# A change to a kernel

A Trainium2 kernel in raw Bass. Each change is traced through the code before it is run; then its result is given, and at the end why.

## The inputs

From the reference program:

~~~python
kernel_name = 'mk_conv_preact_d2_conv_nhwc128_r4_c935c3'
~~~

The reference program's inputs, by name, type and shape:

~~~text
x: float32 [16, 32, 32, 32]
L0_conv_ln_w: float32 [32]
L0_conv_ln_b: float32 [32]
L0_conv_Wq: float32 [32, 128]
L0_conv_Wk: float32 [32, 128]
L0_conv_Wv: float32 [32, 128]
L0_conv_Wg: float32 [32, 128]
L0_conv_bg: float32 [128]
L0_conv_Wo: float32 [128, 32]
L0_conv_bo: float32 [32]
L1_conv_alpha_in: float32 [1]
L1_conv_beta_in: float32 [1]
L1_conv_W_la: float32 [32, 32]
L1_conv_b_la: float32 [32]
L1_conv_W_ga: float32 [32, 32]
L1_conv_b_ga: float32 [32]
L1_conv_W_lb: float32 [32, 32]
L1_conv_b_lb: float32 [32]
L1_conv_W_gb: float32 [32, 32]
L1_conv_b_gb: float32 [32]
L1_conv_alpha_o: float32 [1]
L1_conv_beta_o: float32 [1]
L1_conv_W_go: float32 [32, 32]
L1_conv_b_go: float32 [32]
L1_conv_W_lo: float32 [32, 32]
L1_conv_b_lo: float32 [32]
~~~

## The kernel

This version passes the check below. Parts that the changes do not touch are left out, as marked.

~~~python
import concourse.bass as bass
from concourse import mybir
from contextlib import ExitStack
f32 = mybir.dt.float32
f16 = mybir.dt.float16
bf16 = mybir.dt.bfloat16
ACT = mybir.ActivationFunctionType
ALU = mybir.AluOpType
AX = mybir.AxisListType
N, L, D, H, C = 16, 32, 32, 8, 16
A2, A4 = 4, 8
SB = 4
NS = L // SB
QS = SB * A4
COLS = QS * N
HP = H // 2
EPS = 1e-5
HI, LO = 0, 1
def build(nc, x, ln_w, ln_b, Wq, Wk, Wv, Wg, bg, Wo, bo, al_in, be_in, W_la, b_la, W_ga, b_ga,
          W_lb, b_lb, W_gb, b_gb, al_o, be_o, W_go, b_go, W_lo, b_lo, out):
    ctx = ExitStack()
    with ctx:
        def sb(name, shape, dt=f32):
            return ctx.enter_context(nc.sbuf_tensor(name, shape, dt))
        sem_names = {}
        def sem(name):
            s = ctx.enter_context(nc.semaphore(name))
            sem_names[name] = s
            return s
# ... lines 30 to 37 left out
        Z = sb("Z", [128, 2, A4, A2, D, SB, 2], f16)
        t_sb = sb("t_sb", [128, 2, QS, H, N], f16)
        S_sb = sb("S_sb", [128, QS, A2, N])
        PP = sb("PP", [128, 2, QS, 128], f16)
        P2 = PP[:, 0].rearrange("p q (k m) -> p q k m", k=2)
        PT = PP[:, 1]
        u_sb = sb("u_sb", [128, H, QS, N])
        th = sb("th", [128, 2, HP, COLS])
        og = sb("og", [128, HP, COLS])
        sums = sb("sums", [128, QS * A2])
        rden = sb("rden", [128, QS * A2])
# ... lines 49 to 63 left out
        Wv_bd = sb("Wv_bd", [128, H, A2, C])
        wo_in = sb("wo_in", [128, HP, D])
        a2mask = sb("a2mask", [128, A2])
        Wo_h = sb("Wo_h", [128, HP, A2, D])
        bg_in = sb("bg_in", [128, HP])
        bg_h = sb("bg_h", [128, HP])
        w_bc = sb("w_bc", [128, D])
        b_bc = sb("b_bc", [128, D])
# ... lines 72 to 116 left out
        x1_nfb = xT[:, :].rearrange("p (b f n) -> p b n f", f=A4, n=N)
        k_sb = og[:, :, :].rearrange("p h c -> p (h c)")
        kT = th[:, :, :, :].rearrange("p k h c -> p (k h c)")
        tg = Z[:, :, :, :, :, :, :].rearrange("p r f e d b k -> p (r f e d b k)").bitcast(f32)
        x2 = tg[:, 4096:8192]
        tg = tg[:, 0:4096]
        half_n = lambda v, u: v[:, L // 2 * (u % 2):L // 2 * (u % 2) + L // 2, 4 * (u // 2):4 * (u // 2) + 4]
        unit = lambda v, u: half_n(v.rearrange("p (b n f) -> p b n f", n=N, f=A4), u).rearrange("p b n f -> p b (n f)")
        kT_bnf = kT.rearrange("p (f n b) -> p b n f", f=A4, n=N)
        bank_lo = lambda u: PS[(7, 0, 3, 4, 5, 6, 7, 0)[UNITS.index(u)]]
        out_tok = u_sb[:, :, :, :].rearrange("p h q i -> p (h q i)").rearrange("p (a b d) -> p a b d", a=A2, b=L)
        zn_dram = nc.dram_tensor("zn_dram", [N, A4, NS, A2, D * SB * 2], f16, kind="Internal").ap()
        k_dram = nc.dram_tensor("k_dram", [D, A4, A2, N * L], f32, kind="Internal").ap()
        PS = [ctx.enter_context(nc.psum_tensor(f"PS{i}", [128, 512], f32)) for i in range(8)]
# ... lines 131 to 171 left out
        s_max = sem("s_max")
        s_sub = sem("s_sub")
        s_exp = sem("s_exp")
        p_sum = sem("p_sum")
        p_rec = sem("p_rec")
        p_nrm = sem("p_nrm")
        p_hi = sem("p_hi")
        p_lo = sem("p_lo")
        pt_mm = sem("pt_mm")
        pt_ok = [sem("pt_ok0"), sem("pt_ok1")]
        u_mm = sem("u_mm")
        u_ok = sem("u_ok")
        o_mm = sem("o_mm")
        o_ok = sem("o_ok")
        w_mm = sem("w_mm")
        x1_ok = sem("x1_ok")
        x1_sq = sem("x1_sq")
        x1_st = sem("x1_st")
        g2_ok = sem("g2_ok")
        g2_mm = sem("g2_mm")
        bbd_z = sem("bbd_z")
        z1_m = [sem("z1_m0"), sem("z1_m1")]
        z1_h = sem("z1_h")
        z1_l = [sem("z1_l0"), sem("z1_l1")]
        pj_mm = sem("pj_mm")
        pj_th = sem("pj_th")
        pj_ok = sem("pj_ok")
        bbd_ld = [sem("bbd_ld0"), sem("bbd_ld1")]
        k_mm = sem("k_mm")
        k_cp = sem("k_cp")
        k_sq = sem("k_sq")
        k_st = [sem("k_st0"), sem("k_st1")]
        kT_ld = [sem(f"kT_ld{g}") for g in range(4)]
        go_mm = sem("go_mm")
        go_th = sem("go_th")
        k_ok = sem("k_ok")
        ks_mm = sem("ks_mm")
        lo_mm = sem("lo_mm")
        lo_s = sem("lo_s")
        lo_g = sem("lo_g")
        x2_ok = [sem("x2_ok0"), sem("x2_ok1")]
        x2_mm = sem("x2_mm")
        x2_cp = [sem("x2_cp0"), sem("x2_cp1")]
        out_st = sem("out_st")
        LZ, LV = 7, 4
        LOOPS = (NS - 4) // 2
        UNITS = (0, 2, 4, 1, 3, 5, 6, 7)
        POOL_UNITS = (0, 2, 1, 3)
        NZ_MASKS, NZ_Z = 15, 3
        WTS, WTS2 = 16 * 11, 16 * 16
        def bcast(ap, axis, n):
            v = ap.unsqueeze(axis)
            return v.to_broadcast([n if i == axis else s for i, s in enumerate(v.shape)])
        def wait_zn(engine, j):
            if isinstance(j, int) and j == 0:
                engine.wait_ge(ln_0, LZ)
            else:
                engine.wait_ge(ln_z, LZ * j)
        block = ctx.enter_context(nc.Block())
        x_src = x.rearrange("n (f e) b c -> (n f) e (b c)", e=A2)
        out_dst = out.rearrange("n (f e) b c -> (n f) e (b c)", e=A2)
        def sp_store(sp, j, par):
            wait_zn(sp, j)
            sp.dma_start(zn_dram.rearrange("n f s e m -> (n f) s (e m)")[:, bass.ds(j, 1)],
                         zn_tok[:, par].rearrange("p e d b k -> p (e d b k)").unsqueeze(1)).then_inc(zn_st[par], 16)
        def sp_period(sp, j, par, half, last=False):
            sp.wait_ge(zT_ok, j + 1)
            if isinstance(j, int) and j in (1, 2):
                sp.wait_ge(s_mm, 4 * j)
            for e in range(A2):
                rows = slice(D * e, D * e + D)
                sp.dma_start(zbd[rows, e], znT[rows]).then_inc(zbd_ld, 16)
            if not last:
                sp_store(sp, j + 1, 1 - par)
            else:
                sp.wait_ge(u_mm, 8 * (j - 1))
            sp.wait_ge(zn_st[par], 16 * (half + 1))
            for copy in range(2):
                for e in range(A2):
                    r0 = 64 * copy + N * e
                    sp.dma_start(Z[r0:r0 + N, par, :, e].rearrange("p f d b k -> p f (d b k)"),
                                 zn_dram[:, :, bass.ds(j, 1), e].rearrange("n f s m -> n (f s) m")
                                 ).then_inc(Z_ld[par], 16)
        @block.sync
        def _(sp):
            for e in range(A2):
                sp.dma_start(x_tok[:, e].rearrange("p b d -> p (b d)"), x_src[:, e]).then_inc(x_in[e], 16)
            for k, w in enumerate((Wq, Wk)):
                sp.dma_start(wq_in[:, k], w).then_inc(wts_in, 16)
            sp.dma_start(wg_in[:, :, :].rearrange("p h c -> p (h c)"),
                         Wg.unsqueeze(0).to_broadcast([A2, D, H * C])).then_inc(wts_in, 16)
            sp.dma_start(wv_in[:, :, :].rearrange("p h c -> p (h c)"),
                         Wv.unsqueeze(0).to_broadcast([A2, D, H * C])).then_inc(wts_in, 16)
            sp.dma_start(w_bc[:, :], ln_w.partition_broadcast(128)).then_inc(wts_in, 16)
            sp.dma_start(b_bc[:, :], ln_b.partition_broadcast(128)).then_inc(wts_in, 16)
            for r in range(2):
                rows = slice(64 * r, 64 * r + 64)
                sp.dma_start(wo_in[rows].rearrange("p k d -> p (k d)"),
                             Wo[r].unsqueeze(0).to_broadcast([A2, C, HP * D])).then_inc(wts_in, 16)
                sp.dma_start(bg_in[rows], bg[r].unsqueeze(0).to_broadcast([A2, C, HP])).then_inc(wts_in, 16)
            sp.dma_start(bo_col[:, :], bo.unsqueeze(0).to_broadcast([A2, D]).unsqueeze(2)).then_inc(wts_in, 16)
            for m, w in enumerate((W_ga, W_gb, W_la, W_lb)):
                sp.dma_start(w1_in[D * m:D * m + D], w.unsqueeze(1).to_broadcast([D, A2, D])).then_inc(wts2_in, 16)
            for m, w in enumerate((W_go, W_lo)):
                sp.dma_start(w2_in[D * m:D * m + D], w.unsqueeze(1).to_broadcast([D, A2, D])).then_inc(wts2_in, 16)
            sp.wait_ge(zeros_w, 1)
            for m, b in enumerate((b_ga, b_gb, b_la, b_lb)):
                sp.dma_start(b1_in[0:65:32, m // 2, m % 2], b.partition_broadcast(3)).then_inc(wts2_in, 16)
            for k, b in ((Bgo, b_go), (Blo, b_lo)):
                sp.dma_start(col[:, k:k + 1], b.unsqueeze(0).to_broadcast([A2, D]).unsqueeze(2)).then_inc(wts2_in, 16)
            for k, v in ((Ain, al_in), (Bin, be_in), (Aout, al_o), (Bout, be_o)):
                sp.dma_start(col[:, k:k + 1], v.partition_broadcast(128)).then_inc(wts2_in, 16)
            sp.wait_ge(zeros_z, NZ_MASKS + NZ_Z)
            sp_store(sp, 0, 0)
            for j in range(3):
                sp_period(sp, j, j % 2, j // 2)
            with sp.Fori(0, LOOPS) as it:
                for i in range(2):
                    sp_period(sp, 2 * it + 3 + i, 1 - i, it + 1 + i)
            sp_period(sp, NS - 1, 1, NS // 2 - 1, last=True)
            def bbd_load(g):
                sp.wait_ge(pj_ok, 16 * (g + 1))
                if g == 0:
                    sp.wait_ge(bbd_z, 2)
                if g >= 2:
                    sp.wait_ge(k_mm, 2 * (g - 1))
                for n in range(4):
                    rows = slice(L * n, L * n + L)
                    sp.dma_start(bbd[g % 2][rows, n].rearrange("p j c -> p (j c)"),
                                 b_buf[g % 2][rows].rearrange("p j c -> p (j c)")).then_inc(bbd_ld[g % 2], 16)
            def k_move(g):
                parts = 2 if g == 3 else 1
                cs = D // parts
                for h in range(parts):
                    sp.wait_ge(k_cp, 2 * g + (h + 1) * 2 // parts)
                    src = k_sb.rearrange("p (s c m) -> p s c m", s=2, c=8)[:, g % 2, 8 // parts * h:8 // parts * (h + 1)]
                    dst = k_dram[cs * h:cs * (h + 1), :, :, 128 * g:128 * g + 128]
                    sp.dma_start(dst.rearrange("(c8 c4) f e m -> c4 (f e) c8 m", c4=4)
                                 .rearrange("c4 i c8 m -> (c4 i) c8 m"), src).then_inc(k_st[h], 16)
                for h in range(parts):
                    sp.wait_ge(k_st[h], 16 * (g + 1) if h == 0 else 16)
                    for e in range(A2):
                        rows = slice(D * e + cs * h, D * e + cs * (h + 1))
                        sp.dma_start(kT.rearrange("p (f m) -> p f m", f=A4)[rows, :, 128 * g:128 * g + 128],
                                     k_dram[cs * h:cs * (h + 1), :, e, 128 * g:128 * g + 128]).then_inc(kT_ld[g], 16)
            bbd_load(0)
            bbd_load(1)
            k_move(0)
            bbd_load(2)
            k_move(1)
            bbd_load(3)
            k_move(2)
            k_move(3)
            for i, n in ((0, 2), (2, 2), (4, 2), (6, 1), (7, 1)):
                for m in range(i, i + n):
                    sp.wait_ge(x2_cp[m % 2], m // 2 + 1)
                sp.dma_start(out_dst[:, :, SB * D * i:SB * D * (i + n)],
                             out_tok[:, :, SB * i:SB * (i + n)].rearrange("p e b d -> p e (b d)")).then_inc(out_st, 16)
            sp.wait_ge(out_st, 16 * 5)
        def pool_ln_front(pool, j, par):
            z = zc[:, par].rearrange("p e b d -> p e (b d)").rearrange("p e (b d) -> p e b d", d=D)
            if not isinstance(j, int) or j >= 2:
                wait_zn(pool, j - 2)
            nc.gpsimd.tensor_tensor(z, x_tok[:, :, bass.ds(j * SB, SB), :],
                                    bcast(bcast(gn_r[:, :], 1, SB), 1, A2), ALU.mult).then_inc(ln_z, 1)
            pool.wait_ge(ln_z, LZ * (j - 1) + 1)
            zf = zc[:, par].rearrange("p e b d -> p (e b) d")
            nc.gpsimd.tensor_tensor(zf, zf, bcast(gn_sh[:, :], 1, A2 * SB), ALU.add).then_inc(ln_z, 1)
        def pool_ln_back(pool, j, par):
            zf = zc[:, par].rearrange("p e b d -> p (e b) d")
            pool.wait_ge(ln_v, LV * (j + 1))
            nc.gpsimd.tensor_tensor(ln_rs[:, par], ln_ve[:, par], minus_half[:, 0:A2 * SB], ALU.pow).then_inc(ln_z, 1)
            pool.wait_ge(ln_z, LZ * (j - 1) + 3)
            nc.gpsimd.tensor_tensor(zf, zf, bcast(ln_rs[:, par], 2, D), ALU.mult).then_inc(ln_z, 1)
            pool.wait_ge(ln_z, LZ * (j - 1) + 4)
            nc.gpsimd.tensor_tensor(zf, zf, bcast(w_bc[:, :], 1, A2 * SB), ALU.mult).then_inc(ln_z, 1)
            pool.wait_ge(ln_z, LZ * (j - 1) + 5)
            nc.gpsimd.tensor_tensor(zf, zf, bcast(b_bc[:, :], 1, A2 * SB), ALU.add).then_inc(ln_z, 1)
        def pool_ln_low(pool, j, par):
            pool.wait_ge(ln_a, j + 1)
            hl = zn_tok[:, par].rearrange("p e d b k -> p e b d k")
            nc.gpsimd.tensor_tensor(hl[:, :, :, :, LO], zc[:, par], hl[:, :, :, :, HI], ALU.subtract).then_inc(ln_z, 1)
        def pool_norm(pool, m, ks):
            pool.wait_ge(p_rec, 2 * m + ks[0] // 2 + 1)
            for k in ks:
                P = S_sb[:, 8 * k:8 * k + 8].rearrange("p q a n -> p (q a) n")
                nc.gpsimd.tensor_tensor(P, P, bcast(rden[:, 32 * k:32 * k + 32], 2, N), ALU.mult).then_inc(p_nrm, 1)
        def p_low(engine, ops, m, ks):
            for k in ks:
                P = S_sb[:, 8 * k:8 * k + 8].rearrange("p q a n -> p q (a n)")
                engine.wait_ge(p_hi, 4 * m + k + 1)
                ops.tensor_tensor(P2[:, 8 * k:8 * k + 8, LO], P, P2[:, 8 * k:8 * k + 8, HI],
                                  ALU.subtract).then_inc(p_lo, 1)
        def pool_sqx(pool, s):
            pool.wait_ge(x1_ok, s + 1)
            v = xT[:, bass.ds(s * COLS, COLS)]
            nc.gpsimd.tensor_tensor(sqx[:, :], v, v, ALU.mult).then_inc(x1_sq, 1)
        def pool_period(pool, j, par, tail=True, LN=True, stats=True):
# ... lines 370 to 380 left out
            if tail and not (isinstance(j, int) and j == 1):
                p_low(pool, nc.gpsimd, j - 1, (0, 1, 2, 3))
        def z1_norm(engine, ops, g, done):
            for n in range(4 * g, 4 * g + 4):
                ops.tensor_scalar(z1f[g % 2][:, :, n % 4], xT[:, :].rearrange("p (b f n) -> p f b n", f=A4, n=N)[:, :, :, n],
                                  g2[:, 10, n:n + 1], g2[:, 11, n:n + 1], ALU.mult, ALU.add).then_inc(done, 1)
        def z1_low(engine, ops, g, done):
            halves = 2 if g == 0 else 1
            for k in range(halves):
                fs = slice(A4 // halves * k, A4 // halves * (k + 1))
                engine.wait_ge(z1_h, g + k + 1 + (g > 0))
                ops.tensor_tensor(z1[LO][:, fs, 4 * g:4 * g + 4], z1f[g % 2][:, fs], z1[HI][:, fs, 4 * g:4 * g + 4],
                                  ALU.subtract).then_inc(done, 1)
        def pool_clear2():
            zeros = lambda v: nc.gpsimd.memset(v, 0.0)
            zeros(B1[:, :, :, :, :].rearrange("p k e m d -> p (k e m d)").bitcast(f32))
            zeros(W1_bd[:, :, :, :, :, :].rearrange("p l k e m d -> p (l k e m d)").bitcast(f32))
            zeros(Wgo_bd[:, :, :, :].rearrange("p l e d -> p (l e d)").bitcast(f32))
            zeros(Wlo_bd[:, :, :].rearrange("p e d -> p (e d)"))
            nc.gpsimd.memset(ones_bf[:, :], 1.0)
            nc.gpsimd.memset(ones_col[:, :], 1.0)
            nc.gpsimd.memset(allsum[:, 0], 1.0 / (A2 * N * D))
            nc.gpsimd.memset(allsum[:, 1], 1.0 / (N * L * L * D)).then_inc(zeros_w2, 1)
        @block.gpsimd
        def _(pool):
            nc.gpsimd.memset(minus_half[:, :], -0.5).then_inc(zeros_z, 1)
            seq = seqsum[:, :].rearrange("p (n f) -> p n f", f=A4)
            chn = chsum[:, :].rearrange("p (e c) -> p e c", c=D)
            nc.gpsimd.memset(ident[:, :], 0.0).then_inc(zeros_z, 1)
            nc.gpsimd.memset(seqsum[:, :], 1.0 / (L * L)).then_inc(zeros_z, 1)
            nc.gpsimd.memset(headmask[:, :], 1.0).then_inc(zeros_z, 1)
            nc.gpsimd.memset(chsum[:, :], 0.0).then_inc(zeros_z, 1)
            pool.wait_ge(zeros_z, 5)
            nc.gpsimd.affine_select(out=ident[:, :], in_=ident[:, :], compare_op=ALU.not_equal, fill=1.0, base=0,
                                    pattern=[[-1, 128]], channel_multiplier=1).then_inc(zeros_z, 1)
            nc.gpsimd.affine_select(out=seq, in_=seq, compare_op=ALU.is_ge, fill=0.0, base=0,
                                    pattern=[[-A4, N], [0, A4]], channel_multiplier=1).then_inc(zeros_z, 1)
            nc.gpsimd.affine_select(out=headmask[:, :], in_=headmask[:, :], compare_op=ALU.is_ge, fill=0.0, base=0,
                                    pattern=[[-C, H]], channel_multiplier=1).then_inc(zeros_z, 1)
            pool.wait_ge(zeros_z, 8)
            nc.gpsimd.affine_select(out=seq, in_=seq, compare_op=ALU.is_ge, fill=0.0, base=A4 - 1,
                                    pattern=[[A4, N], [0, A4]], channel_multiplier=-1).then_inc(zeros_z, 1)
            nc.gpsimd.affine_select(out=headmask[:, :], in_=headmask[:, :], compare_op=ALU.is_ge, fill=0.0, base=C - 1,
                                    pattern=[[C, H]], channel_multiplier=-1).then_inc(zeros_z, 1)
            for k in range(A2):
                if k:
                    pool.wait_ge(zeros_z, 10 + k)
                nc.gpsimd.affine_select(out=chn, in_=chn, compare_op=ALU.not_equal, fill=1.0 / (L * L), base=-D * k,
                                        pattern=[[0, A2], [-1, D]], channel_multiplier=1).then_inc(zeros_z, 1)
            nc.gpsimd.tensor_copy(ident16[:, :], ident[:, :]).then_inc(zeros_z, 1)
            nc.gpsimd.memset(zbd[:, :, :, :].rearrange("p e k c -> p (e k c)").bitcast(f32), 0.0).then_inc(zeros_z, 1)
            for k in range(2):
                nc.gpsimd.memset(Z[:, k].rearrange("p f e d b k -> p (f e d b k)").bitcast(f32), 0.0).then_inc(zeros_z, 1)
            pool_clear2()
            pool.wait_ge(gn_ok, 10)
            pool.wait_ge(wts_in, WTS)
            pool_ln_front(pool, 1, 1)
            for j in range(3):
                pool_period(pool, j, j % 2, tail=j >= 1, stats=False)
            with pool.Fori(0, LOOPS) as it:
                for i in range(2):
                    pool_period(pool, 2 * it + 3 + i, 1 - i)
            for j in range(NS - 1, NS + 2):
                pool_period(pool, j, j % 2, tail=j <= NS, LN=j < NS - 1)
            nc.gpsimd.memset(bbd[1].rearrange("p n j c -> p (n j c)"), 0.0).then_inc(bbd_z, 1)
            pool.wait_ge(u_mm, 8 * NS)
            nc.gpsimd.memset(bbd[0].rearrange("p n j c -> p (n j c)"), 0.0).then_inc(bbd_z, 1)
            pool.wait_ge(g2_ok, 15)
            z1_norm(pool, nc.gpsimd, 1, z1_m[1])
            pool.wait_ge(z1_l[0], 2)
            z1_norm(pool, nc.gpsimd, 2, z1_m[1])
            pool.wait_ge(z1_l[0], 3)
            z1_norm(pool, nc.gpsimd, 3, z1_m[1])
            z1_low(pool, nc.gpsimd, 2, z1_l[1])
            z1_low(pool, nc.gpsimd, 3, z1_l[1])
            pool.wait_ge(k_ok, 5)
            nc.gpsimd.tensor_tensor(col[:, KR:KR + 1], col[:, RV:RV + 1], minus_half[:, 0:1], ALU.pow).then_inc(rsq_k, 1)
            for u in POOL_UNITS:
                pool.wait_ge(lo_g, UNITS.index(u) + 1)
                v = half_n(x2.rearrange("p (b n f) -> p b n f", n=N, f=A4), u)
                nc.gpsimd.tensor_tensor(v, v, half_n(x1_nfb, u), ALU.add).then_inc(x2_ok[0], 1)
        def act_ln_square(act, j, par):
            act.wait_ge(ln_v, LV * j + 2)
            nc.scalar.activation(sq[:, 0:512], zc[:, par].rearrange("p e b d -> p (e b d)"),
                                 ACT.Square).then_inc(ln_q, 1)
        def act_ln_high(act, j, par, half):
            if isinstance(j, int) and j == 0:
                act.wait_ge(ln_0, 6)
            else:
                act.wait_ge(ln_z, LZ * (j - 1) + 6)
            if not isinstance(j, int) or j >= 2:
                act.wait_ge(zn_st[par], 16 * half)
            nc.scalar.copy(zn_tok[:, par].rearrange("p e d b k -> p e b d k")[:, :, :, :, HI],
                           zc[:, par]).then_inc(ln_a, 1)
        def act_znT(act, j):
            if isinstance(j, int) and j in (1, 2):
                act.wait_ge(zbd_ld, 64 * j)
            act.wait_ge(zT_mm, j + 1)
            src = bank_w[:, :].bitcast(f16).rearrange("p (k n f) -> p k f n", f=A4, n=N)
            dst = znT[:, :, :].rearrange("p k c -> p (k c)").rearrange("p (k f n) -> p k f n", f=A4, n=N)
            nc.scalar.copy(dst, src).then_inc(zT_ok, 1)
        def j_is_late(j):
            return not isinstance(j, int) or j >= 3
        def act_weights(act):
            for g in range(A2):
                rows = slice(D * g, D * g + D)
                nc.scalar.copy(Wv_bd[rows, :, g], wv_in[rows]).then_inc(wprep_a, 1)
            act.wait_ge(wT_mm, 4)
            nc.scalar.mul(w12_f[:, 64:128], PS[6][:, 64:128], 0.5)
            nc.scalar.copy(w12_f[:, 0:64], PS[6][:, 0:64])
            nc.scalar.copy(w12_f[:, 128:192], PS[6][:, 128:192]).then_inc(wprep_a, 1)
        def act_period(act, j, par, half, tail=True, B=True, A=True, LN=True):
            s, m = j - 2, j - 1
            early = isinstance(j, int) and j < 2
            def u_copies(ks):
                for k in ks:
                    act.wait_ge(u_mm, 8 * s + k + 1)
                    nc.scalar.copy(u_sb[:, :, 4 * k:4 * k + 4].rearrange("p h q i -> p q h i"),
                                   bank_u(k)[:, :].rearrange("p (q h i) -> p q h i", q=4, h=H)).then_inc(u_ok, 1)
            def p_high(ks):
                for k in ks:
                    act.wait_ge(p_nrm, 4 * m + k + 1)
                    if not isinstance(m, int) or m >= 1:
                        act.wait_ge(pt_mm, 4 * (m - 1) + k + 1)
                    nc.scalar.copy(P2[:, 8 * k:8 * k + 8, HI],
                                   S_sb[:, 8 * k:8 * k + 8].rearrange("p q a n -> p q (a n)")).then_inc(p_hi, 1)
            def t_high(hs):
                for h in hs:
                    act.wait_ge(t_mm, H * j + h + 1)
                    nc.scalar.copy(t_sb[:, HI, :, h], bank_tg(h)[:, :].rearrange("p (q i) -> p q i", i=N)).then_inc(t_hi, 1)
            def exps(ks):
                for k in ks:
                    act.wait_ge(s_sub, 4 * j + k + 1)
                    v = S_sb[:, 8 * k:8 * k + 8].rearrange("p q a n -> p (q a n)")
                    nc.scalar.activation(v, v, ACT.Exp).then_inc(s_exp, 1)
            def gates(ks):
                for k in ks:
                    act.wait_ge(g_mm, HP * j + k + 1)
                    nc.scalar.activation(th[:, par, k], bank_tg(H + k)[:, :], ACT.Tanh, bias=bg_h[:, k:k + 1],
                                         scale=0.5).then_inc(g_th, 1)
            def PT_copy(k):
                act.wait_ge(pt_mm, 4 * s + k + 1)
                nc.scalar.copy(PT[:, 8 * k:8 * k + 8].rearrange("p q m -> p (q m)"),
                               bank_b(k)[:, :].bitcast(f16)).then_inc(pt_ok[1], 1)
            if B:
                PT_copy(1)
            if A and j_is_late(j):
                act_znT(act, j)
            if B:
                PT_copy(3)
                u_copies(range(4))
            if LN and not early:
                act_ln_square(act, j + 1, 1 - par)
            if B:
                u_copies(range(4, 8))
            if early:
                if j == 0:
                    t_high(range(H))
                    act_ln_high(act, 1, 1, 0)
                    act_weights(act)
                else:
                    t_high((0, 1, 2))
                    act_ln_square(act, 2, 0)
                    t_high((3,))
                    p_high((0, 1))
                    t_high((4, 5))
                    p_high((2, 3))
                    t_high((6, 7))
                exps((0,))
                gates((0, 1))
                exps((1,))
                gates((2, 3))
                if j == 0:
                    act_znT(act, 1)
                    exps((2, 3))
                else:
                    exps((2,))
                    act_ln_high(act, 2, 0, 1)
                    exps((3,))
                    act_znT(act, 2)
                return
            if A:
                t_high(range(H))
            if LN:
                act_ln_high(act, j + 1, 1 - par, half + par)
            if tail:
                p_high(range(4))
            if A:
                exps((0,))
                gates((0, 1))
                exps((1, 2))
                gates((2,))
                exps((3,))
                gates((3,))
        @block.scalar
        def _(act):
            act.wait_ge(zeros_z, 1)
            nc.scalar.activation(scrap[:, 0:1], minus_half[:, 0:1], ACT.Sqrt, scale=-1.0)
            for e in range(A2):
                act.wait_ge(x_in[e], 16)
                if e >= 1:
                    act.wait_ge(sqred, e)
                nc.scalar.activation(sq[:, :], x_tok[:, e].rearrange("p b d -> p (b d)"), ACT.Square).then_inc(sq_ok, 1)
                nc.scalar.copy(x_perm[:, :, e], x_tok[:, e]).then_inc(xp_ok, 1)
            def xT_copy(i):
                act.wait_ge(xT_mm, i + 1)
                nc.scalar.copy(xT[:, COLS * i:COLS * i + COLS].rearrange("p (b f n) -> p b f n", f=A4, n=N),
                               PS[2 + i % 2][:, :].rearrange("p (b n f) -> p b f n", f=A4, n=N)).then_inc(xT_ok, 1)
            for i in range(2):
                xT_copy(i)
# ... lines 591 to 595 left out
            for g in range(A2):
                rows = slice(D * g, D * g + D)
                nc.scalar.mul(A_bd[rows, HI, :, g], PS[1][rows, 0:256].rearrange("p (h d) -> p h d", h=H),
                              0.25).then_inc(wprep_a, 1)
# ... lines 600 to 610 left out
            for g in range(A2):
                rows = slice(D * g, D * g + D)
                nc.scalar.copy(Wg_bd[rows, HI, :, g], wg_in[rows]).then_inc(wprep_a, 1)
            for j in range(3):
# ... lines 615 to 623 left out
            nc.scalar.activation(sqx[:, :], xT[:, (NS - 1) * COLS:], ACT.Square).then_inc(x1_sq, 1)
            act.wait_ge(g2_ok, 12)
            nc.scalar.activation(g2[:, 6], g2[:, 5], ACT.Sqrt).then_inc(rsq, 1)
            nc.scalar.activation(scrap[:, 0:1], minus_half[:, 0:1], ACT.Tanh)
            def z1_high(g):
                if g == 0:
                    act.wait_ge(z1_m[0], 4)
                else:
                    act.wait_ge(z1_m[1], 4 * g)
                halves = 2 if g == 0 else 1
                for k in range(halves):
                    fs = slice(A4 // halves * k, A4 // halves * (k + 1))
                    nc.scalar.copy(z1[HI][:, fs, 4 * g:4 * g + 4], z1f[g % 2][:, fs]).then_inc(z1_h, 1)
            z1_high(0)
            def gates(g):
                for f in range(A4):
                    if A4 * g + f in (2, 6, 13):
                        z1_high((2, 6, 13).index(A4 * g + f) + 1)
                    i = A4 * g + f
                    act.wait_ge(pj_mm, i + 1)
                    if i >= 3:
                        act.wait_ge(pj_ok, 2 * (i - 2))
                    nc.scalar.activation(gt[i % 3].rearrange("p a m c -> p (a m c)"), PS[i % 3][:, 0:256],
                                         ACT.Tanh, scale=0.5).then_inc(pj_th, 1)
            def k_copies(g):
                if g == 0:
                    act.wait_ge(z1_l[1], 2)
                for h in range(2):
                    i = 2 * g + h
                    act.wait_ge(k_mm, i + 1)
                    if g >= 2:
                        act.wait_ge(k_st[0], 16 * (g - 1))
                    dst = k_sb.rearrange("p (s c m) -> p s c m", s=2, c=8)[:, g % 2, 4 * h:4 * h + 4]
                    nc.scalar.activation(dst.rearrange("p c m -> p (c m)"), PS[3 + i % 4][:, :], ACT.Identity,
                                         accum_out=ksum[:, 0, i:i + 1]).then_inc(k_cp, 1)
                    nc.scalar.activation(sq[:, 512 * h:512 * h + 512], PS[3 + i % 4][:, :], ACT.Square,
                                         accum_out=ksum[:, 1, i:i + 1]).then_inc(k_sq, 1)
            gates(0)
            gates(1)
            k_copies(0)
            gates(2)
            k_copies(1)
            gates(3)
            k_copies(2)
            act.wait_ge(g2_ok, 9)
            def out_gates(js):
                for j in js:
                    act.wait_ge(go_mm, j + 1)
                    nc.scalar.activation(tg[:, 512 * j:512 * j + 512], PS[j % 3][:, :], ACT.Tanh,
                                         bias=col[:, BGH:BGH + 1], scale=0.5).then_inc(go_th, 1)
            out_gates(range(0, 6))
            k_copies(3)
            out_gates((6, 7))
            act.wait_ge(k_ok, 12)
            for u in UNITS:
                act.wait_ge(lo_mm, UNITS.index(u) + 1)
                nc.scalar.activation(unit(x2, u), bank_lo(u)[:, :].rearrange("p (b m) -> p b m", m=32),
                                     ACT.Identity, bias=col[:, CV:CV + 1], scale=col[:, KS:KS + 1]).then_inc(lo_s, 1)
            for i in range(0, NS, 2):
                act.wait_ge(x2_mm, i + 1)
                nc.scalar.copy(out_tok[:, :, SB * i:SB * i + SB].rearrange("p e b d -> p b e d"),
                               PS[1 + i % 3][:, :].rearrange("p (b e d) -> p b e d", b=SB, e=A2)).then_inc(x2_cp[0], 1)
        def dve_ln_centre(dve, j, par):
            z = zc[:, par].rearrange("p e b d -> p (e b) d")
            if isinstance(j, int) and j == 0:
                dve.wait_ge(ln_0, 2)
            else:
                dve.wait_ge(ln_z, LZ * (j - 1) + 2)
            nc.vector.tensor_reduce(ln_mu[:, par], z, op=ALU.add, axis=AX.X).then_inc(ln_v, 1)
            dve.wait_ge(ln_v, LV * j + 1)
            nc.vector.scalar_tensor_tensor(out=z, in0=bcast(ln_mu[:, par], 2, D), scalar=-1.0 / D, in1=z,
                                           op0=ALU.mult, op1=ALU.add).then_inc(ln_v, 1)
        def dve_ln_rstd(dve, j, par):
            dve.wait_ge(ln_q, j + 1)
            nc.vector.tensor_reduce(ln_var[:, par], sq[:, 0:512].rearrange("p (t d) -> p t d", d=D), op=ALU.add,
                                    axis=AX.X).then_inc(ln_v, 1)
            dve.wait_ge(ln_v, LV * j + 3)
            nc.vector.tensor_scalar(ln_ve[:, par], ln_var[:, par], 1.0 / D, EPS, ALU.mult, ALU.add).then_inc(ln_v, 1)
        def dve_sums(dve, m, ks):
            for k in ks:
                dve.wait_ge(s_exp, 4 * m + k + 1)
                nc.vector.tensor_reduce(sums[:, 32 * k:32 * k + 32], S_sb[:, 8 * k:8 * k + 8]
                                        .rearrange("p q a n -> p (q a) n"), op=ALU.add, axis=AX.X).then_inc(p_sum, 1)
        def dve_stats(dve, s):
            dve.wait_ge(x1_ok, s + 1)
            nc.vector.tensor_reduce(st1[:, 0, bass.ds(s, 1)].rearrange("p s n -> p (s n)"),
                                    xT[:, bass.ds(s * COLS, COLS)].rearrange("p (q n) -> p n q", n=N),
                                    op=ALU.add, axis=AX.X).then_inc(x1_st, 1)
            dve.wait_ge(x1_sq, s + 1)
            nc.vector.tensor_reduce(st1[:, 1, bass.ds(s, 1)].rearrange("p s n -> p (s n)"),
                                    sqx[:, :].rearrange("p (q n) -> p n q", n=N),
                                    op=ALU.add, axis=AX.X).then_inc(x1_st, 1)
        def dve_reciprocal(dve, m, half):
            dve.wait_ge(p_sum, 4 * m + 2 * half + 2)
            if not isinstance(m, int) or m >= 1:
                dve.wait_ge(p_nrm, 4 * m)
            nc.vector.reciprocal(rden[:, 64 * half:64 * half + 64], sums[:, 64 * half:64 * half + 64]).then_inc(p_rec, 1)
        def dve_period(dve, j, par, tail=True, B=True, A=True, LN=True, stats=True):
# ... lines 722 to 739 left out
            if isinstance(j, int) and j == NS + 1:
                dve_biases2(dve)
            for h in range(H if A else 0):
                dve.wait_ge(t_hi, H * j + h + 1)
                nc.vector.tensor_tensor(t_sb[:, LO, :, h], bank_tg(h)[:, :].rearrange("p (q i) -> p q i", i=N),
                                        t_sb[:, HI, :, h], ALU.subtract).then_inc(t_lo, 1)
                if isinstance(j, int) and j == 1:
                    if h == 1:
                        dve_ln_rstd(dve, 2, 0)
                    if h in (3, 5):
                        p_low(dve, nc.vector, 0, (h - 3, h - 2))
            for k in range(HP if B else 0):
                dve.wait_ge(o_mm, HP * s + k + 1)
                dve.wait_ge(g_th, HP * s + k + 1)
                nc.vector.scalar_tensor_tensor(out=og[:, k], in0=th[:, par, k], scalar=1.0, in1=bank_b(k)[:, :],
                                               op0=ALU.add, op1=ALU.mult).then_inc(o_ok, 1)
            for k in range(4 if A else 0):
                S = bank_s(k)[:, :].rearrange("p (r n) -> p r n", n=N)
# ... lines 758 to 775 left out
        def dve_weights2(dve):
            dve.wait_ge(zeros_w2, 1)
            dve.wait_ge(wprep_a, 14)
            for g in range(A2):
                rows = slice(D * g, D * g + D)
                for kind in range(2):
                    nc.vector.tensor_copy(W1_bd[rows, HI, kind, g].rearrange("p m d -> p (m d)"),
# ... lines 783 to 786 left out
            for g in range(A2):
                rows = slice(D * g, D * g + D)
                for kind in range(2):
                    nc.vector.tensor_tensor(W1_bd[rows, LO, kind, g].rearrange("p m d -> p (m d)"),
# ... lines 791 to 795 left out
        def dve_biases2(dve):
# ... lines 797 to 809 left out
            for r in range(3):
                row = slice(32 * r, 32 * r + 1)
                nc.vector.tensor_copy(B1[row, :, :, :, :].rearrange("p k e m d -> p k e (m d)"),
                                      bcast(b1_s[row, r].rearrange("p k m d -> p k (m d)"), 2, A2)).then_inc(wprep2, 1)
            assert n + 3 == WPREP2
        def zero(v):
            return nc.vector.memset(v, 0.0)
        @block.vector
        def _(dve):
# ... lines 819 to 859 left out
            for g in range(A2):
                rows = slice(D * g, D * g + D)
                nc.vector.scalar_tensor_tensor(out=A_bd[rows, LO, :, g], in0=PS[1][rows, 0:256]
                                               .rearrange("p (h d) -> p h d", h=H), scalar=0.25,
# ... lines 864 to 882 left out
            nc.vector.tensor_tensor(Wo_h[:, :, :, :], bcast(wo_in[:, :, :], 2, A2),
                                    bcast(bcast(a2mask[:, :], 2, D), 1, HP), ALU.mult).then_inc(wprep, 1)
            dve_ln_rstd(dve, 1, 1)
            dve.wait_ge(wprep_a, 9)
            for g in range(A2):
                rows = slice(D * g, D * g + D)
                nc.vector.tensor_tensor(Wg_bd[rows, LO, :, g], wg_in[rows], Wg_bd[rows, HI, :, g],
                                        ALU.subtract).then_inc(wprep, 1)
# ... lines 891 to 898 left out
            def step(n, ins):
                ins.then_inc(g2_ok, 1)
                dve.wait_ge(g2_ok, n)
# ... lines 902 to 926 left out
            for i in range(4 * A4):
# ... lines 928 to 932 left out
                lin = PS[i % 3][:, 256:512].rearrange("p (a m c) -> p a m c", a=A2, m=2)
                for m, dst in ((0, a_buf), (1, b_buf)):
                    nc.vector.scalar_tensor_tensor(out=dst[g % 2][:, A2 * f:A2 * f + A2], in0=gt[i % 3][:, :, m],
                                                   scalar=1.0, in1=lin[:, :, m], op0=ALU.add,
                                                   op1=ALU.mult).then_inc(pj_ok, 1)
                if i == 2:
                    z1_low(dve, nc.vector, 1, z1_l[0])
            def kstep(n, ins):
                ins.then_inc(k_ok, 1)
                dve.wait_ge(k_ok, n)
            dve.wait_ge(k_cp, 8)
            dve.wait_ge(k_sq, 8)
            kstep(1, nc.vector.tensor_reduce(ksum2[:, :], ksum[:, :, :], op=ALU.add, axis=AX.X))
# ... lines 946 to 973 left out
        def mm(o, l, r, start=True, stop=True):
            return nc.tensor.matmul(o, l, r, start=start, stop=stop)
        def split_mm(o, wt, mv):
            mm(o, wt[HI], mv[HI], True, False)
            mm(o, wt[LO], mv[HI], False, False)
            return mm(o, wt[HI], mv[LO], False, True)
        def pe_znT(pe, j, par):
            wait_zn(pe, j)
            if not isinstance(j, int) or j >= 3:
                pe.wait_ge(x1_ok, j - 2)
            zt = bank_w[:, :].bitcast(f16)
            tok = zn_tok[:, par].rearrange("p e d b k -> p (e d) b k")
            for k in (HI, LO):
                for b in range(SB):
                    at = 128 * (SB * k + b)
                    last = nc.tensor.transpose(zt[:, at:at + 128], tok[:, :, b, k], ident16[:, :])
            last.then_inc(zT_mm, 1)
        def pe_t(pe, j):
            pe.wait_ge(zT_ok, j + 1)
            for h in range(H):
                if h >= 3:
                    pe.wait_ge(t_lo, H * j + h - 2)
                elif not isinstance(j, int) or j >= 1:
                    pe.wait_ge(g_th, HP * (j - 1) + h + 2)
                split_mm(bank_tg(h)[:, :], [A_bd[:, k, h].rearrange("p e d -> p (e d)") for k in (HI, LO)],
                         [znT[:, k] for k in (HI, LO)]).then_inc(t_mm, 1)
        def pe_gate(pe, j, ks):
            for k in ks:
                if k < 3:
                    pe.wait_ge(t_lo, H * j + H - 2 + k)
                else:
                    pe.wait_ge(g_th, HP * j + 1)
                split_mm(bank_tg(H + k)[:, :],
                         [Wg_bd[:, p, 2 * k:2 * k + 2].rearrange("p h e c -> p (h e c)") for p in (HI, LO)],
                         [znT[:, p] for p in (HI, LO)]).then_inc(g_mm, 1)
        def pe_scores(pe, j, ks):
            if ks[0] == 0:
                pe.wait_ge(t_lo, H * (j + 1))
                pe.wait_ge(zbd_ld, 64 * (j + 1))
            for k in ks:
                if k >= 2:
                    pe.wait_ge(s_sub, 4 * j + k - 1)
                elif not isinstance(j, int) or j >= 1:
                    pe.wait_ge(s_sub, 4 * (j - 1) + k + 3)
                for q in range(8 * k, 8 * k + 8):
                    last = split_mm(bank_s(k)[:, 64 * (q % 8):64 * (q % 8) + 64],
                                    [t_sb[:, p, q].rearrange("p h i -> p (h i)") for p in (HI, LO)],
                                    [zbd[:, :, p, N * q:N * q + N] for p in (HI, LO)])
                last.then_inc(s_mm, 1)
        def pe_PT(pe, s, ks):
            for k in ks:
                pe.wait_ge(p_lo, 4 * s + k + 1)
                if k >= 2:
                    pe.wait_ge(pt_ok[k % 2], 2 * s + 1)
                for q in range(8 * k, 8 * k + 8):
                    last = nc.tensor.transpose(bank_b(k)[:, :].bitcast(f16)[:, 128 * (q % 8):128 * (q % 8) + 128],
                                               P2[:, q].rearrange("p k m -> p (k m)"), ident16[:, :])
                last.then_inc(pt_mm, 1)
# ... lines 1032 to 1037 left out
                    pe.wait_ge(u_ok, 8 * s + k - 3)
                for q in range(4 * k, 4 * k + 4):
                    b, f = divmod(q, A4)
                    o = bank_u(k)[:, 128 * (q % 4):128 * (q % 4) + 128]
                    Zq = Z[:, par, f].rearrange("p e d b k -> p (e d) b k")[:, :, b]
                    mm(o, Zq[:, :, HI], PT[:, q], True, False)
                    last = mm(o, Zq[:, :, LO], PT[:, q], False, True)
                last.then_inc(u_mm, 1)
        def pe_o(pe, s):
            pe.wait_ge(u_ok, 8 * (s + 1))
            for k in range(HP):
                if k >= 2:
                    pe.wait_ge(o_ok, HP * s + k - 1)
                for r in range(2):
                    last = mm(bank_b(k)[64 * r:64 * r + 64], Wv_bd[:, 2 * k + r].rearrange("p e c -> p (e c)"),
                              u_sb[:, 2 * k + r].rearrange("p q i -> p (q i)"))
                last.then_inc(o_mm, 1)
        def pe_out(pe, s, ks):
            for k in ks:
                pe.wait_ge(o_ok, HP * s + k + 1)
                last = mm(bank_w[:, :], Wo_h[:, k].rearrange("p e d -> p (e d)"), og[:, k], k == 0, k == HP - 1)
            if ks[-1] == HP - 1:
                last.then_inc(w_mm, 1)
        def pe_period(pe, j, par, half, B=True, A=True):
            s = j - 2
            if not B:
                pe_t(pe, j)
                pe_scores(pe, j, (0, 1))
                if j == 0:
                    pe.wait_ge(wprep, WP1)
                    pe.wait_ge(wprep_a, 13)
                pe_gate(pe, j, range(HP))
                if j == 0:
                    pe_znT(pe, 1, 1)
                pe_scores(pe, j, (2, 3))
                if j == 1:
                    pe_znT(pe, 2, 0)
                return
            pe_PT(pe, s, (0, 1))
            if A and j_is_late(j):
                pe_znT(pe, j, par)
            if B:
                pe_PT(pe, s, (2, 3))
                pe_u(pe, s, par, half)
            if A:
                pe_t(pe, j)
            if B:
                pe_o(pe, s)
            for scores, gate, proj in (((0, 1), (0, 1), (0,)), ((2,), (), (1, 2)), ((3,), (2, 3), (3,))):
                if A:
                    pe_scores(pe, j, scores)
                if A and gate == (0, 1):
                    pe_gate(pe, j, gate)
                if B:
                    pe_out(pe, s, proj)
                if A and gate == (2, 3):
                    pe_gate(pe, j, gate)
        @block.tensor
        def _(pe):
            pe.wait_ge(wts_in, WTS)
            pe.wait_ge(zeros_z, NZ_MASKS)
            for k in range(2):
                last = nc.tensor.transpose(PS[4][:, D * k:D * k + D], wq_in[:, k], ident[0:D, 0:D])
            last.then_inc(wT_mm, 1)
            pe.wait_ge(xp_ok, A2)
            for i in range(NS):
# ... lines 1104 to 1139 left out
            def project(g):
                for f in range(A4):
# ... lines 1142 to 1150 left out
                    W = [W1_bd[:, p].rearrange("p k e m d -> p (k e m d)") for p in (HI, LO)]
# ... lines 1152 to 1155 left out
            def triangle(g):
                pe.wait_ge(bbd_ld[g % 2], 64 * (g // 2 + 1))
                for h in range(2):
                    i = 2 * g + h
                    if i >= 4:
                        pe.wait_ge(k_sq, i - 3)
                    for c in range(16 * h, 16 * h + 16):
                        c8, c4 = divmod(c, 4)
                        last = mm(PS[3 + i % 4][L * c4:L * c4 + L, 128 * (c8 % 4):128 * (c8 % 4) + 128],
                                  a_buf[g % 2][:, :, c], bbd[g % 2][:, :, :, c])
                    last.then_inc(k_mm, 1)
            project(0)
            project(1)
            triangle(0)
            project(2)
            triangle(1)
            project(3)
            triangle(2)
            def out_gates(js):
                for j in js:
                    if j < 3:
                        pe.wait_ge(pj_ok, 64)
                    else:
                        pe.wait_ge(go_th, j - 2)
                    split_mm(PS[j % 3][:, :], [Wgo_bd[:, p].rearrange("p e d -> p (e d)") for p in (HI, LO)],
                             [z1[p].rearrange("p f n b -> p b n f")[:, SB * j:SB * j + SB] for p in (HI, LO)]
                             ).then_inc(go_mm, 1)
            out_gates(range(0, 6))
            triangle(3)
            out_gates((6,))
            pe.wait_ge(k_ok, 1)
            mm(PS[7][:, 0:2], allsum[:, 1], ksum2[:, :]).then_inc(ks_mm, 1)
            out_gates((7,))
            def lo(u):
                mm(bank_lo(u)[:, :], Wlo_bd[:, :, :].rearrange("p e d -> p (e d)"), half_n(kT_bnf, u)).then_inc(lo_mm, 1)
            for u, engine_sem, n in ((0, k_ok, 2),
                                     (2, go_th, 8),
                                     (4, k_sq, 8), (1, k_sq, 8), (3, k_sq, 8), (5, k_sq, 8),
                                     (6, lo_s, 1), (7, lo_s, 2)):
                pe.wait_ge(engine_sem, n)
                pe.wait_ge(kT_ld[u // 2], 128 if u >= 6 else 64)
                lo(u)
            for i in range(NS):
                if i % 4 == 0:
                    for k, units in enumerate((POOL_UNITS, [u for u in UNITS if u not in POOL_UNITS])):
                        pe.wait_ge(x2_ok[k], max(n + 1 for n, u in enumerate(units) if u % 2 <= i // 4))
                if i >= 3:
                    pe.wait_ge(x2_cp[(i - 3) % 2], (i - 3) // 2 + 1)
                for b in range(SB):
                    at = 128 * (SB * i + b)
                    last = nc.tensor.transpose(PS[1 + i % 3][:, 128 * b:128 * b + 128], x2[:, at:at + 128], ident[:, :])
                last.then_inc(x2_mm, 1)
_INS = ["x", "L0_conv_ln_w", "L0_conv_ln_b", "L0_conv_Wq", "L0_conv_Wk", "L0_conv_Wv", "L0_conv_Wg", "L0_conv_bg",
        "L0_conv_Wo", "L0_conv_bo", "L1_conv_alpha_in", "L1_conv_beta_in", "L1_conv_W_la", "L1_conv_b_la",
        "L1_conv_W_ga", "L1_conv_b_ga", "L1_conv_W_lb", "L1_conv_b_lb", "L1_conv_W_gb", "L1_conv_b_gb",
        "L1_conv_alpha_o", "L1_conv_beta_o", "L1_conv_W_go", "L1_conv_b_go", "L1_conv_W_lo", "L1_conv_b_lo"]
def kernel(**inputs):
    import numpy as _np
    import concourse.bacc as _bacc
    from concourse.bass_utils import run_bass_kernel_spmd as _run
    nc = _bacc.Bacc("TRN2", target_bir_lowering=False, num_devices=1)
    arrays, args = {}, []
    for name in _INS:
        a = _np.ascontiguousarray(inputs[name])
        if name == "L0_conv_Wo":
            a = _np.ascontiguousarray(a.reshape(HP, 2, C, D).transpose(1, 2, 0, 3).reshape(2, C, HP * D))
        if name == "L0_conv_bg":
            a = _np.ascontiguousarray(a.reshape(HP, 2, C).transpose(1, 2, 0))
        arrays[f"in_{name}"] = a
        args.append(nc.dram_tensor(f"in_{name}", a.shape, mybir.dt.from_np(a.dtype), kind="ExternalInput").ap())
    out = nc.dram_tensor("out_x", (N, L, L, D), f32, kind="ExternalOutput").ap()
    build(nc, *args, out)
# ... lines 1228 to 1230 left out
~~~

## The check

Each version is built for the chip and then run in the instruction-level simulator with its race detector on. The run must end, and the outputs must be finite and agree with the reference within bounds. A version can fail by a data race, a semaphore race, a deadlock, NaN or inf, wrong values, a read of memory that it has not written, or a refusal by the build. The simulator fills memory that was never written with NaN and refuses most reads of bytes that still belong to an earlier tile. The race detector takes semaphore waits and drains, with what follows from them, as order. Queue order serves between TensorE's matmuls and transposes, except in the row-tile case below; on another engine it does not order a compute instruction's write after an earlier compute instruction's read, whatever the distance. It also counts as data races, when nothing orders them, two engines on one PSUM bank and 32-partition quadrant, reads included; two matmuls from different row tiles of one tiling mode into one bank and quadrant; and two Pool instructions in which different Q7 cores both read or both write the same 16 partitions, the cores being counted from each operand's start partition. A wait on an engine's compute instruction covers its earlier compute instructions. Most reads of SBUF or PSUM bytes last written under another tensor's name are refused, padding included.

## Change 1, to the kernel above

~~~diff
--- before.py
+++ after.py
@@ -200,7 +200,7 @@
         k_mm = sem("k_mm")
         k_cp = sem("k_cp")
         k_sq = sem("k_sq")
-        k_st = [sem("k_st0"), sem("k_st1")]
+        k_st = sem("k_st")
         kT_ld = [sem(f"kT_ld{g}") for g in range(4)]
         go_mm = sem("go_mm")
         go_th = sem("go_th")
@@ -252,6 +252,17 @@
                     sp.dma_start(Z[r0:r0 + N, par, :, e].rearrange("p f d b k -> p f (d b k)"),
                                  zn_dram[:, :, bass.ds(j, 1), e].rearrange("n f s m -> n (f s) m")
                                  ).then_inc(Z_ld[par], 16)
+        def k_store(engine, g):
+            engine.wait_ge(k_cp, 2 * g + 2)
+            src = k_sb.rearrange("p (s c m) -> p s c m", s=2, c=8)[:, g % 2]
+            dst = k_dram[:, :, :, 128 * g:128 * g + 128]
+            engine.dma_start(dst.rearrange("(c8 c4) f e m -> c4 (f e) c8 m", c4=4)
+                             .rearrange("c4 i c8 m -> (c4 i) c8 m"), src).then_inc(k_st, 16)
+        def k_load(engine, g):
+            engine.wait_ge(k_st, 16 * (g + 1))
+            for e in range(A2):
+                engine.dma_start(kT.rearrange("p (f m) -> p f m", f=A4)[D * e:D * e + D, :, 128 * g:128 * g + 128],
+                                 k_dram[:, :, e, 128 * g:128 * g + 128]).then_inc(kT_ld[g], 16)
         @block.sync
         def _(sp):
             for e in range(A2):
@@ -299,29 +310,17 @@
                     rows = slice(L * n, L * n + L)
                     sp.dma_start(bbd[g % 2][rows, n].rearrange("p j c -> p (j c)"),
                                  b_buf[g % 2][rows].rearrange("p j c -> p (j c)")).then_inc(bbd_ld[g % 2], 16)
-            def k_move(g):
-                parts = 2 if g == 3 else 1
-                cs = D // parts
-                for h in range(parts):
-                    sp.wait_ge(k_cp, 2 * g + (h + 1) * 2 // parts)
-                    src = k_sb.rearrange("p (s c m) -> p s c m", s=2, c=8)[:, g % 2, 8 // parts * h:8 // parts * (h + 1)]
-                    dst = k_dram[cs * h:cs * (h + 1), :, :, 128 * g:128 * g + 128]
-                    sp.dma_start(dst.rearrange("(c8 c4) f e m -> c4 (f e) c8 m", c4=4)
-                                 .rearrange("c4 i c8 m -> (c4 i) c8 m"), src).then_inc(k_st[h], 16)
-                for h in range(parts):
-                    sp.wait_ge(k_st[h], 16 * (g + 1) if h == 0 else 16)
-                    for e in range(A2):
-                        rows = slice(D * e + cs * h, D * e + cs * (h + 1))
-                        sp.dma_start(kT.rearrange("p (f m) -> p f m", f=A4)[rows, :, 128 * g:128 * g + 128],
-                                     k_dram[cs * h:cs * (h + 1), :, e, 128 * g:128 * g + 128]).then_inc(kT_ld[g], 16)
             bbd_load(0)
             bbd_load(1)
-            k_move(0)
+            k_store(sp, 0)
+            k_load(sp, 0)
             bbd_load(2)
-            k_move(1)
+            k_store(sp, 1)
+            k_load(sp, 1)
             bbd_load(3)
-            k_move(2)
-            k_move(3)
+            k_store(sp, 2)
+            k_store(sp, 3)
+            k_load(sp, 3)
             for i, n in ((0, 2), (2, 2), (4, 2), (6, 1), (7, 1)):
                 for m in range(i, i + n):
                     sp.wait_ge(x2_cp[m % 2], m // 2 + 1)
@@ -453,6 +452,7 @@
             z1_norm(pool, nc.gpsimd, 3, z1_m[1])
             z1_low(pool, nc.gpsimd, 2, z1_l[1])
             z1_low(pool, nc.gpsimd, 3, z1_l[1])
+            k_load(pool, 2)
             pool.wait_ge(k_ok, 5)
             nc.gpsimd.tensor_tensor(col[:, KR:KR + 1], col[:, RV:RV + 1], minus_half[:, 0:1], ALU.pow).then_inc(rsq_k, 1)
             for u in POOL_UNITS:
@@ -552,11 +552,10 @@
                 gates((2, 3))
                 if j == 0:
                     act_znT(act, 1)
-                    exps((2, 3))
                 else:
-                    exps((2,))
                     act_ln_high(act, 2, 0, 1)
-                    exps((3,))
+                exps((2, 3))
+                if j == 1:
                     act_znT(act, 2)
                 return
             if A:
@@ -652,7 +651,7 @@
                     i = 2 * g + h
                     act.wait_ge(k_mm, i + 1)
                     if g >= 2:
-                        act.wait_ge(k_st[0], 16 * (g - 1))
+                        act.wait_ge(k_st, 16 * (g - 1))
                     dst = k_sb.rearrange("p (s c m) -> p s c m", s=2, c=8)[:, g % 2, 4 * h:4 * h + 4]
                     nc.scalar.activation(dst.rearrange("p c m -> p (c m)"), PS[3 + i % 4][:, :], ACT.Identity,
                                          accum_out=ksum[:, 0, i:i + 1]).then_inc(k_cp, 1)
@@ -1066,10 +1065,12 @@
                 if j == 0:
                     pe.wait_ge(wprep, WP1)
                     pe.wait_ge(wprep_a, 13)
-                pe_gate(pe, j, range(HP))
+                pe_gate(pe, j, (0, 1, 2))
+                pe_scores(pe, j, (2,))
+                pe_gate(pe, j, (3,))
                 if j == 0:
                     pe_znT(pe, 1, 1)
-                pe_scores(pe, j, (2, 3))
+                pe_scores(pe, j, (3,))
                 if j == 1:
                     pe_znT(pe, 2, 0)
                 return
@@ -1193,7 +1194,7 @@
                                      (4, k_sq, 8), (1, k_sq, 8), (3, k_sq, 8), (5, k_sq, 8),
                                      (6, lo_s, 1), (7, lo_s, 2)):
                 pe.wait_ge(engine_sem, n)
-                pe.wait_ge(kT_ld[u // 2], 128 if u >= 6 else 64)
+                pe.wait_ge(kT_ld[u // 2], 64)
                 lo(u)
             for i in range(NS):
                 if i % 4 == 0:
~~~

### Trace

1. The hunks in order.
   - `k_st`: a pair of semaphores becomes one.
   - New `k_store(engine, g)` and `k_load(engine, g)`: they touch `k_sb` (over `og`), `k_dram`, `kT` (over `th`), `k_cp`, `k_st`, `kT_ld[g]`.
   - `block.sync`: `k_move` is removed. The order becomes store 0, load 0, bbd 2, store 1, load 1, bbd 3, store 2, store 3, load 3.
   - `block.gpsimd`: `k_load(pool, 2)` goes in after `z1_low(..., 3, ...)`, before the `k_ok` wait.
   - `act_period` early branch: at j = 1, `act_ln_high(act, 2, 0, 1)` moves ahead of `exps((2,))`.
   - `k_copies`: the wait names the single `k_st`.
   - `pe_period` early branch: `pe_scores(pe, j, (2,))` moves ahead of gate 3.
   - Final `lo` loop: the `kT_ld[3]` target drops from 128 to 64.

2. Counts on `kT_ld`. `A2` is 4, so `for e in range(A2)` in `k_load` issues four DMAs of 16, which is 64 per group. Group 3 formerly had two halves, 8 × 16 = 128. It now has 64, matching `pe.wait_ge(kT_ld[u // 2], 64)`. Each `kT_ld[g]` is incremented by one load only, and the wait takes its full total.

3. Shapes. `k_load` writes rows `D * e : D * e + 32` of `kT` viewed as [128, 8, 512], columns 128g to 128g+127, from `k_dram[:, :, e, ...]` of [32, 8, 128]. That is the former single-part form. `k_store` writes all of c8 = 8, c4 = 4, with the destination viewed as [(c4 f e) = 128, 8, 128] against `src` of [128, 8, 128]. A plain fp32 copy from the Pool queue is legal, and the destination is SBUF. Nothing here is out of bounds, and every `k_dram` column read by load g is written by store g.

4. Early periods: can the moved scores deadlock? At j = 0, PE runs t, scores 0 and 1, gates 0 to 2, scores 2, gate 3, znT(1), scores 3.
   - Scores 2 waits `s_sub` at 4·0 + 2 − 1 = 1, which is the subtraction of scores 0.
   - Gate 3 waits `g_th` 1, which ACT gives after `exps((0,))`; that needs `s_sub` 1 only.
   - Scores 3 waits `s_sub` 2.
   - ACT's gate 2 needs `g_mm` 3, issued before scores 2, and gate 3 needs `g_mm` 4.

   No wait on a visible line points back at a later step. At j = 1 the values are `s_sub` 5 and 6 and `g_th` 5, in the same pattern. `bank_s`, `bank_tg` and part of `dve_period` are left out, so the banks cannot be named. The moved scores keep their `s_sub` wait and gate 3 keeps its `g_th` wait.

5. Does `znT` survive until gate 3? `pe_znT(1)` is still issued after gate 3, and ACT overwrites `znT` only after `zT_mm` 2. Matmuls complete in program order by the Trainium skill's TensorE page, so gate 3 has finished reading. Scores read `t_sb` and `zbd`, not `znT`.

6. ACT at j = 1: does `act_ln_high(2)` ahead of `exps((2,))` close a cycle? It waits `ln_z` at 7·1 + 6 = 13 and `zn_st[0]` 16. The LN step for token block 2 rests on `dve_ln_rstd(dve, 2, 0)`, called at h = 1 of DVE's t loop, before its scores loop. The `sq` it needs comes from `act_ln_square(act, 2, 0)`, earlier on ACT. The body of `pool_period` is left out; the printed norm helper works on `m`, whose exponentials belong to the preceding period. No visible cycle appears.

7. `k_st` on SP and ACT, first trips.
   - Store 0 brings the total to 16. `k_load(sp, 0)` waits 16 before store 1 is issued, so only store 0 can meet that 16.
   - Store 1 brings it to 32, and `k_load(sp, 1)` waits 32 before store 2 is issued.
   - ACT's `k_copies(2)` waits 16 and `k_copies(3)` waits 32. Store 1 follows SP's wait on 16, and store 2 follows SP's wait on 32. So these values are unambiguous, and the `k_sb` slot reuse is safe.

8. `k_st`, last trips. SP runs `k_store(sp, 2)`, `k_store(sp, 3)`, `k_load(sp, 3)`, with no wait on 48 between the two stores. Store 2 waits `k_cp` 6 and store 3 waits `k_cp` 8. Pool, on its own queue, runs `engine.wait_ge(k_st, 48)`. Could some other chain hold store 3 until store 2 has landed?
   - `k_cp` 7 and 8 come from `k_copies(3)`, which waits `k_mm` 7 and 8 and `k_st` 32. That 32 covers stores 0 and 1 only.
   - `k_mm` 7 and 8 come from `triangle(3)`, which waits `bbd_ld[1]` 128 and `k_sq` 3 and 4. `bbd_load(3)` is issued before store 2.
   - The gates ahead of `k_copies(3)` wait `go_mm`, and PE's side waits `pj_ok` and `go_th`.
   - `kT_ld[2]`, the only signal that follows Pool's wait on 48, is read only by `lo(4)` and `lo(5)`, after triangle 3.

   No edge runs from the completion of store 2 to the issue of store 3.

9. What that means at the wait. With 32 reached, store 2 and store 3 can both be in flight on one semaphore. The Trainium skill's DMA page says each participating engine posts its own +1, completion is not FIFO per issuing engine, and two DMAs in flight on one semaphore let early increments of the later one fill the count. So Pool's 48 can be met by, say, 10 increments of store 2 and 6 of store 3. The increments that satisfy `k_st >= 48` are not determined. The old code waited `k_st[0]` 48 on SP before issuing group 3's stores, and gave group 3's second half its own semaphore.

10. Consequence for data. If 48 is met early, `k_load(pool, 2)` reads `k_dram` columns 256 to 383 while store 2 is still writing them: an unordered DRAM read and write. It follows from the same ambiguous wait. SP's wait on 64 is the total of all four stores, so `k_load(sp, 3)` is sound.

11. Does Pool's place block anything else? Its z1 work is issued before the load. Store 2 needs `bbd_load(3)`, hence `pj_ok` 64, which needs `z1` group 3, done earlier on Pool. After the load, Pool waits `k_ok` 5, which DVE reaches from `k_cp` 8 and `k_sq` 8 without `kT_ld`. No cycle. Overwriting `th` by the `kT` write follows `k_cp` through the store's wait, provided the count means what it says.

12. Weighing. The early-period reordering and the `kT_ld` counts close on visible lines. The unresolved fault is the shared `k_st`: Pool's wait on 48 with stores 2 and 3 both outstanding. The order is missing on every schedule, even if the actual timing would have store 2 land long before. The forecast is a semaphore race on `k_st`, with the DRAM race on `k_dram` second as its consequence.

Verdict before the run: it fails with a semaphore race (chance of passing: 5 in 100).

### Result

The version failed with a semaphore race.

~~~text
SemaphoreRace: SP (I-287) increments semaphore 176:k_st from 48 to 64 and is not ordered after Pool (I-635)'s wait for it >= 48, which can be met by SP (I-285) (incremented it to 48) and also by this update: on hardware the wait may pass after either.
~~~

## Trying a fix

Steps 8 and 9 found this fault: I-285 is store 2, which takes k_st from 32 to 48, I-287 is store 3, which takes it from 48 to 64, and Pool's I-635 is the wait for 48 in k_load(pool, 2). Splitting k_st by group parity keeps both stores in flight.

~~~diff
--- before.py
+++ after.py
@@ -201,5 +201,5 @@
         k_cp = sem("k_cp")
         k_sq = sem("k_sq")
-        k_st = sem("k_st")
+        k_st = [sem("k_st0"), sem("k_st1")]
         kT_ld = [sem(f"kT_ld{g}") for g in range(4)]
         go_mm = sem("go_mm")
@@ -258,7 +258,7 @@
             dst = k_dram[:, :, :, 128 * g:128 * g + 128]
             engine.dma_start(dst.rearrange("(c8 c4) f e m -> c4 (f e) c8 m", c4=4)
-                             .rearrange("c4 i c8 m -> (c4 i) c8 m"), src).then_inc(k_st, 16)
+                             .rearrange("c4 i c8 m -> (c4 i) c8 m"), src).then_inc(k_st[g % 2], 16)
         def k_load(engine, g):
-            engine.wait_ge(k_st, 16 * (g + 1))
+            engine.wait_ge(k_st[g % 2], 16 * (g // 2 + 1))
             for e in range(A2):
                 engine.dma_start(kT.rearrange("p (f m) -> p f m", f=A4)[D * e:D * e + D, :, 128 * g:128 * g + 128],
@@ -652,5 +652,5 @@
                     act.wait_ge(k_mm, i + 1)
                     if g >= 2:
-                        act.wait_ge(k_st, 16 * (g - 1))
+                        act.wait_ge(k_st[g % 2], 16 * (g // 2))
                     dst = k_sb.rearrange("p (s c m) -> p s c m", s=2, c=8)[:, g % 2, 4 * h:4 * h + 4]
                     nc.scalar.activation(dst.rearrange("p c m -> p (c m)"), PS[3 + i % 4][:, :], ACT.Identity,
~~~

Pool then waits for 32 on k_st[0], the total of stores 0 and 2, and SP for 32 on k_st[1], the total of stores 1 and 3. Store 2 follows ACT's wait for 16 through k_cp 6, and store 3 through k_cp 8. The semaphore count returns to the earlier version's. The remaining risk is a fault in the reordered early periods, whose Pool and DVE bodies are partly left out. Chance of passing: 90 in 100.

The patched version passed the check.

The pass confirms the forecast and, on the check's terms, the early-period order and Pool's load; the patched version was not run on a chip. The patch cures the fault and adds no wait: stores 2 and 3 may still be in flight together, on different semaphores, and load 2 stays on Pool. It gives up only the single `k_st` for a pair.

## Why change 1 failed

The deciding rule is in the message, and the Trainium skill's DMA page agrees: of two DMAs in flight on one semaphore, each can fill a wait meant for the other. Before the change, `k_move(2)` ended its store with SP's own wait before `k_move(3)` began. By that page a chip could be harmed: `k_load(pool, 2)` could read `k_dram` columns before their store lands (not run).

The trace in hindsight. The trace's forecast was right. Step 8 decided it, finding no wait on 48 between the last two stores; step 9 drew the ambiguous count from that.

One false phrase stands in step 8: "`kT_ld[2]`, the only signal that follows Pool's wait on 48". On Pool's queue `rsq_k` and four `x2_ok[0]` increments follow it too. None gates store 3, so the conclusion holds.

Steps 4, 6 and 11 rested partly on left-out lines of `dve_period`, `pool_period` and the DVE block. The patched version keeps that reordering and Pool's load, so the doubts about a cycle there are settled for the check. Step 10's stale `k_dram` read was a consequence; the patched version lacks it.

To carry over. When a change merges DMA semaphores and moves a wait to another queue, check that, wherever a wait names a count short of the semaphore's final total, every later DMA on that semaphore is ordered after that wait or after the increments that it counts; DMAs waited for only at their common total, like the four on each `kT_ld[g]`, need no wait between them. A wait on a different semaphore supplies that order only if its increments follow from one of the two; store 3's wait on `k_cp` did not.
